# Relational graph network: degree-normalised convolutions, layer norm and relation-weighted sums

A Trainium2 kernel in raw Bass, and a series of changes to it. Each change is traced through the code, then its result is given.

The kernel runs as a sequence of blocks (`constants`, `prepare`, `build`, `parts`, `aggregate`, `convolve`, `norm_again`, `relation_table`, `relate`, `finish`) in which each engine has its own program and semaphores order the engines. In `build` the vector engine makes one-hot tiles `low` and `keys` in two alternating slots, the tensor engine multiplies them into `bank`, and the scalar engine copies the results into `a_buf`. In `relate` the tensor engine builds pairs that the scalar engine copies into `a_buf`, multiplies whole units into `unit_bank`, and `reduce_unit` on the vector engine adds the three pieces into `per_relation`. `turn_units`, `copy_turned`, `weigh` and `place` then carry these sums through `tail_bank` into `sums`. A flag selects a general path where the fast layout does not hold.

## The inputs

The reference program's inputs, by name, type and shape:

~~~text
x: float32 [6250, 64]
src: int32 [200000]
dst: int32 [200000]
edge_type_8: int32 [200000]
L0_gnn_W1_1: float32 [64, 64]
L0_gnn_W2_1: float32 [64, 64]
L0_gnn_W1_2: float32 [64, 64]
L0_gnn_W2_2: float32 [64, 64]
L1_gnn_weight_r: float32 [8, 64, 64]
~~~

## The kernel

This version passes the check below. Parts that the changes do not touch are left out, as marked.

~~~python
from contextlib import ExitStack
import concourse.bass as bass
from concourse import mybir
P = 128
F32 = mybir.dt.float32
BF16 = mybir.dt.bfloat16
F16 = mybir.dt.float16
I32 = mybir.dt.int32
U32 = mybir.dt.uint32
ALU = mybir.AluOpType
ACT = mybir.ActivationFunctionType
X = mybir.AxisListType.X
EPS = 1e-5
BANK = 512
GROUP = 8
ROW = 32
GROUP_TILES = 3
PIECES = 3
WIN = 128
MARGIN = 62
PAIR_ROW = 16
UNIT = 16
UNITS = 3
UNIT_PAIRS = UNIT // 2
# ... lines 25 to 63 left out
    def __init__(self, sem):
        self.sem, self.n = sem, 0
class Steps:
    def __init__(self, eng, count):
        self.eng, self.count = eng, count
    def did(self, instruction):
        self.count.n += 1
        instruction.then_inc(self.count.sem, 1)
    def wait(self):
        self.eng.wait_ge(self.count.sem, self.count.n)
def bcast(ap, axis, shape):
    return ap.unsqueeze(axis).broadcast_to(shape)
# ... lines 76 to 91 left out
    inverse_root(v, c, m, var, rstd, t, times)
    c.did(v.tensor_tensor(dst, dst, bcast(rstd, 2, full), ALU.mult))
    c.wait()
    c.did(v.tensor_scalar(dst, dst, 0.0, None, ALU.max))
    c.wait()
def inverse_root(v, c, m, y, r, t, times):
    v.sem_inc(m.square, 1)
    v.wait_ge(m.root, times)
    c.did(v.reciprocal(r, r))
    c.wait()
    c.did(v.tensor_tensor(t, r, r, ALU.mult))
    c.wait()
    c.did(v.tensor_tensor(t, t, y, ALU.mult))
    c.wait()
    c.did(v.tensor_scalar(t, t, -0.5, 1.5, ALU.mult, ALU.add))
    c.wait()
    c.did(v.tensor_tensor(r, r, t, ALU.mult))
    c.wait()
# ... lines 110 to 125 left out
        def _(g):
            small = dict(allow_small_or_imprecise_dtypes=True)
            g.iota(m.iota_row[:, :], pattern=[[1, BANK]], base=0, channel_multiplier=0, **small)
            g.iota(m.iota_part[:, :], pattern=[[0, 1]], base=0, channel_multiplier=1, **small)
            g.iota(m.iota_keys[:, :], pattern=[[1, z.PKEYS]], base=0, channel_multiplier=0, **small)
            g.iota(m.iota_low[:, :, :], pattern=[[1, P], [0, 12]], base=0, channel_multiplier=0,
                   **small).then_inc(made, 1)
        @block.vector
        def _(v):
            c = Steps(v, m.steps)
            v.wait_ge(made, 1)
            c.did(v.memset(m.zeros[:, :], 0.0))
            c.did(v.memset(m.ones[:, :], 1.0))
            c.did(v.memset(m.ones16[:, :, :], 1.0))
            c.did(v.tensor_scalar(m.ident[:, :], m.iota_row[:, 0:P], m.iota_part[:, 0:1], None, ALU.is_equal))
            c.did(v.tensor_scalar(m.ident16[:, :], m.iota_row[:, 0:P], m.iota_part[:, 0:1], None, ALU.is_equal))
            c.did(v.tensor_scalar(m.before[:, :], m.iota_row[:, 0:P], m.iota_part[:, 0:1], None, ALU.is_gt))
            c.wait()
def prepare(nc, z, m, d, sem):
    padded, src_in, dst_in, et_in, next_in = (sem(n) for n in (
        "padded", "src_in", "dst_in", "type_in", "next_in"))
    x_in, w_in, patterns = (sem(n) for n in ("x_in", "weights_in", "patterns"))
    fields, scr_out, rows_out, counted = (sem(n) for n in (
        "fields_ready", "scratch_written", "rows_written", "heads_hot"))
    c_made, c_copied, ct_made, ct_copied, pre_made = (sem(n) for n in (
        "counts_made", "counts_copied", "turned_counts", "turned_copied", "prefix_made"))
    starts, turned, bank_free = sem("starts_ready"), sem("tiles_turned"), sem("turn_bank_free")
    landed = [sem(f"group_rows_landed{i}") for i in range(4)]
    slots_free = sem("row_slots_free")
    bad_ready, bad_made, pad_ready = sem("bad_ready"), sem("bad_summed"), sem("pad_ready")
    pair_key_ready, pair_scr_out = sem("pair_key_ready"), sem("pair_key_written")
    pair_hot, pair_counted, pair_copied, pair_total, total_copied, pair_prefix = (sem(f"pairs_{n}") for n in (
        "hot", "counted", "copied", "total", "total_copied", "prefix"))
# ... lines 159 to 161 left out
    with ExitStack() as ctx:
        sb = lambda n, s, t: ctx.enter_context(nc.sbuf_tensor(n, s, t))
        ps = lambda n, s: ctx.enter_context(nc.psum_tensor(n, s, F32))
# ... lines 165 to 198 left out
        with nc.Block() as block:
# ... lines 200 to 227 left out
            def _(a):
# ... lines 229 to 233 left out
                a.dma_start(m.w3[:, :, :], d.w3.rearrange("r d f -> d r f")).then_inc(w_in, 16)
                a.wait_ge(m.square, 1)
                a.activation(m.stat[:, 2, :], m.stat[:, 1, :], ACT.Sqrt).then_inc(m.root, 1)
                a.wait_ge(w_in, 80)
# ... lines 238 to 260 left out
            def _(t):
# ... lines 262 to 266 left out
                t.wait_ge(c_copied, 1)
                t.transpose(p_misc[0:z.GB, 0:z.NB], cnt[:, :], m.ident[0:z.NB, 0:z.NB]).then_inc(ct_made, 1)
                t.wait_ge(ct_copied, 1)
                t.matmul(p_cnt[0:z.NB, 64:64 + z.GB], cnt_t[:, :], m.before[0:z.GB, 0:z.GB], start=True, stop=False)
# ... lines 271 to 277 left out
                t.wait_ge(pair_copied, 1)
                t.matmul(p_misc[0:z.NB, 128:128 + z.PB], pcnt[:, :], ones[:, :], start=True, stop=True).then_inc(pair_total, 1)
                t.wait_ge(total_copied, 1)
                t.matmul(p_cnt[0:z.PB, 256:256 + z.NB], m.before[0:z.PB, 0:z.PB], pcnt[:, :], start=True, stop=False)
                t.matmul(p_cnt[0:z.PB, 256:256 + z.NB], ptot[:, :], m.before[0:z.NB, 0:z.NB],
                         start=False, stop=True).then_inc(pair_prefix, 1)
                t.wait_ge(bad_ready, 1)
                t.matmul(p_misc[0:1, 256:257], bad1[:, :], m.ones[:, 0:1], start=True, stop=True).then_inc(bad_made, 1)
                for n, (f, t0, cntt) in enumerate(flat_groups):
                    if n >= 4:
# ... lines 288 to 293 left out
                for k in range(z.CT // 4):
# ... lines 295 to 297 left out
                    else:
                        t.wait_ge(bank_free, k - 3)
                    for f in range(2):
                        for j in range(4):
                            at = (f * 4 + j) * z.NB
                            mm = t.transpose(turn[(len(flat_groups) + k) % 4][:, at:at + z.NB],
                                             got[:, (k % 4) * 4 + j, f, :], m.ident[0:z.NB, 0:z.NB])
                    mm.then_inc(turned, 1)
            @block.vector
            def _(v):
# ... lines 308 to 311 left out
                c.did(v.memset(next_i[:, :], z.NP - 1))
                c.wait()
                v.sem_inc(padded, 1)
                c.did(v.memset(m.x[:, z.NB - 1, :], 0.0))
                c.wait()
                v.sem_inc(padded, 1)
                c.did(v.memset(pad[:, 0, :], 0.0))
                c.did(v.memset(pad[:, 1:3, :], -1.0))
                c.did(v.memset(ones[:, :], 1.0))
                c.did(v.memset(bad[:, :], 0.0))
                c.wait()
                v.sem_inc(pad_ready, 1)
                v.wait_ge(src_in, 32)
# ... lines 325 to 433 left out
                layernorm_relu(v, c, z, m, m.x[:, :, :], m.h[:, :, :], m.s[:, :, :], m.stat, 1)
                off = offset[:, :, :, :].rearrange("p b c t -> p b (c t)")
                for k in range(z.CT // 4):
                    v.wait_ge(turned, k + 1)
                    bank = turn[(len(flat_groups) + k) % 4]
                    half = 4 * z.NB
                    view = lambda b: b[:, :].rearrange("p (b c) -> p b c", c=z.CT)[:, :, 4 * k:4 * k + 4]
                    c.did(v.tensor_copy(view(m.low), bank[:, 0:half].rearrange("p (j b) -> p b j", j=4)))
                    c.did(v.tensor_tensor(view(m.key), bank[:, half:2 * half].rearrange("p (j b) -> p b j", j=4),
                                          off[:, :, 4 * k:4 * k + 4], ALU.subtract))
                    c.wait()
                    v.sem_inc(slots_free, 1)
                    v.sem_inc(bank_free, 1)
                c.wait()
def build(nc, z, m, d, sem):
    low_hot, key_hot, group_made, pair_copied = (sem(n) for n in (
        "low_hot", "key_hot", "group_made", "pair_copied"))
    stored = [sem(f"half_stored{i}") for i in range(2)]
    deg_made, step = sem("degrees_made"), sem("build_step")
    pairs = z.GB // 2
    half = z.GB * z.KEYS // 2
    with ExitStack() as ctx:
        sb = lambda n, s, t: ctx.enter_context(nc.sbuf_tensor(n, s, t))
        low = sb("low_hot_buf", [P, 2, P, 12], BF16)
        keys = sb("key_hot_buf", [P, 2, 12, z.KEYS], BF16)
        a_buf = sb("a_buf", [P, pairs, 2, z.KEYS], BF16)
        bank = [ctx.enter_context(nc.psum_tensor(f"pair{i}", [P, 2, BANK], F32)) for i in range(2)]
        degree = ctx.enter_context(nc.psum_tensor("degree", [P, BANK], F32))
        general = general_buffers(nc, z, ctx, "deg")
        gsem = general_run(m, sem, 0)
        with nc.Block() as block:
            @block.vector
            def _(v):
# ... lines 467 to 469 left out
                with v.Else():
                    with v.Fori(0, z.NB) as b:
                        for k in range(4):
                            v.wait_ge(group_made, z.GB * b + 4 * (k + 1))
                            v.tensor_tensor(low[:, k % 2, :, :], m.iota_low[:, :, :],
                                            bcast(m.low[:, bass.ds(z.CT * b + 12 * k, 12)], 1, [P, P, 12]),
                                            ALU.is_equal).then_inc(low_hot, 1)
                            for j in range(12):
                                ins = v.tensor_scalar(keys[:, k % 2, j, :], m.iota_keys[:, 0:z.KEYS],
                                                      m.key[:, bass.ds(z.CT * b + 12 * k + j, 1)], None, ALU.is_equal)
                                if j % GROUP_TILES == GROUP_TILES - 1:
                                    ins.then_inc(key_hot, 1)
                    v.wait_ge(deg_made, 1)
                    v.tensor_reduce(m.deg_out[:, :], degree[:, 0:z.KEYS].rearrange("p (g s) -> p s g", g=GROUP),
                                    X, ALU.add).then_inc(step, 1)
                    v.wait_ge(step, 1)
            @block.tensor
            def _(t):
# ... lines 488 to 490 left out
                with t.Else():
# ... lines 492 to 494 left out
                    def degrees_of(q):
                        for c in range(2):
                            mm = t.matmul(degree[:, 0:z.KEYS], m.ident16[:, :], a_buf[:, q, c, :],
                                          start=False, stop=False)
                        return mm
                    with t.Fori(0, z.NB) as b:
                        for q in range(pairs):
                            t.wait_ge(pair_copied, pairs * b + (q + 1))
                            for c in range(2):
                                g = 2 * q + c
                                if g % 4 == 0:
                                    t.wait_ge(low_hot, 4 * b + (g // 4 + 1))
                                t.wait_ge(key_hot, z.GB * b + (g + 1))
                                for j in range(GROUP_TILES):
                                    at = g * GROUP_TILES + j
                                    mm = t.matmul(bank[q % 2][:, c, 0:z.KEYS], low[:, at // 12 % 2, :, at % 12],
                                                  keys[:, at // 12 % 2, at % 12, :],
                                                  start=(j == 0), stop=(j == GROUP_TILES - 1))
                                mm.then_inc(group_made, 1)
                            if q >= 1:
                                t.wait_ge(pair_copied, pairs * b + (q + 2))
# ... lines 516 to 520 left out
            @block.scalar
            def _(a):
                bad = a.value_load(m.flag[0:1, 0:1], min_val=0, max_val=1024)
                with a.If(bad > 0):
                    general_scalar(a, z, m, general, gsem, "degree")
                with a.Else():
                    with a.Fori(0, z.NB) as b:
                        for q in range(pairs):
                            if q % (pairs // 2) == 0:
                                a.wait_ge(stored[q // (pairs // 2)], 16 * b + 16)
                            a.wait_ge(group_made, z.GB * b + (8 + 2 * (q + 1)))
                            a.copy(a_buf[:, q, :, :], bank[q % 2][:, :, 0:z.KEYS]).then_inc(pair_copied, 1)
            @block.gpsimd
            def _(g):
                bad = g.value_load(m.flag[0:1, 0:1], min_val=0, max_val=1024)
                with g.If(bad > 0):
                    general_gpsimd(g, z, m, d, general, gsem, "degree")
# ... lines 538 to 566 left out
def general_run(m, sem, run):
    it = Named()
    it.run = run
    it.rows = [sem(f"general_rows{run}{j}") for j in range(8 if run > 0 else 0)]
    g = m.general
    it.hot, it.index, it.used, it.summed, it.moved = g.hot, g.index, g.used, g.summed, g.moved
    it.staged, it.turned, it.placed, it.own = g.staged, g.turned, g.placed, g.own
    return it
def general_buffers(nc, z, ctx, tag):
    sb = lambda n, s, t: ctx.enter_context(nc.sbuf_tensor(f"{n}_{tag}", s, t))
    it = Named()
    it.rows = sb("general_rows", [P, 8, z.D + 1], F32)
    it.hot = sb("general_hot", [P, 8, BANK], F32)
    it.index = sb("general_index", [P, 8], U32)
    it.place = sb("general_place", [P, z.TILES], F32)
    it.sums = sb("general_sums", [z.D + 1, z.SEG * BANK], F32)
    it.stage = sb("general_stage", [z.D + 1, P], F32)
    it.acc = ctx.enter_context(nc.psum_tensor(f"general_acc_{tag}", [P, BANK], F32))
    it.turn = ctx.enter_context(nc.psum_tensor(f"general_turn_{tag}", [P, BANK], F32))
    return it
def general_width(z, kind):
    return {"degree": 1, "sum": z.D + 1, "relation": z.D}[kind]
def general_vector(v, z, m, w, s, kind):
# ... lines 590 to 600 left out
    with v.Fori(0, z.SEG) as p:
        with v.Fori(0, groups) as i:
            v.wait_ge(s.used, p * groups + i + (p0 * groups + 1))
            for j in range(8):
                ins = v.tensor_scalar(w.hot[:, j, :], m.iota_row[:, :], w.place[:, bass.ds(8 * i + j, 1)], None,
                                      ALU.is_equal)
            ins.then_inc(s.hot, 1)
        v.wait_ge(s.summed, p + (p0 + 1))
        v.tensor_copy(w.sums[0:general_width(z, kind), bass.ds(BANK * p, BANK)],
# ... lines 610 to 614 left out
    with v.Fori(0, z.NB) as b:
        v.wait_ge(s.turned, b + (b0 + 1))
        if kind == "degree":
            v.tensor_copy(m.deg_out[:, bass.ds(b, 1)], w.turn[:, 0:1]).then_inc(s.placed, 1)
        else:
            if kind == "sum":
                v.tensor_copy(m.deg_in[:, bass.ds(b, 1)], w.turn[:, z.D:z.D + 1])
            v.tensor_copy(m.s[:, bass.ds(b, 1), :].rearrange("p b f -> p (b f)"), w.turn[:, 0:z.D]).then_inc(s.placed, 1)
    v.wait_ge(s.placed, b0 + z.NB + 1)
def general_tensor(t, z, m, w, s, kind):
    groups = z.TILES // 8
    p0, b0 = s.run * z.SEG, s.run * z.NB
    R = general_width(z, kind)
# ... lines 628 to 651 left out
def general_scalar(a, z, m, w, s, kind):
    groups = z.TILES // 8
    p0, b0 = s.run * z.SEG, s.run * z.NB
    R = general_width(z, kind)
    if kind != "degree":
        index = m.src_index if kind == "sum" else m.row_index
        with a.Fori(0, z.SEG) as p:
            with a.Fori(0, groups) as i:
                a.wait_ge(s.used, p * groups + i + (p0 * groups + 1))
                a.copy(w.index[:, :], index[:, bass.ds(8 * i, 8)]).then_inc(s.index, 1)
    a.wait_ge(s.moved, (s.run + 1) * (z.SEG + 1))
    with a.Fori(0, z.NB) as b:
        a.wait_ge(s.placed, b + (b0 + 1))
        a.copy(w.stage[0:R, :], w.sums[0:R, bass.ds(P * b, P)]).then_inc(s.staged, 1)
# ... lines 666 to 679 left out
def parts(nc, z, m, d, sem, layer):
    g_ready, g_out = (sem(f"{n}{layer}") for n in ("g_ready", "g_stored"))
    full = [P, z.NB, z.D]
    with ExitStack() as ctx:
        rest = ctx.enter_context(nc.sbuf_tensor(f"rest{layer}", full, F32))
# ... lines 685 to 698 left out
            def _(a):
                if layer == 0:
                    a.wait_ge(m.square, 2)
                    a.activation(m.do[:, :], m.stat[:, 0, :], ACT.Sqrt).then_inc(m.root, 1)
            @block.sync
            def _(sp):
                bad = sp.value_load(m.flag[0:1, 0:1], min_val=0, max_val=1024)
                with sp.If(bad > 0):
                    sp.wait_ge(g_ready, 1)
                    sp.dma_start(d.g_table.rearrange("(b p) f -> p b f", p=P), m.s[:, :, :]).then_inc(g_out, 16)
                    sp.wait_ge(g_out, 16)
def aggregate(nc, z, m, d, sem, layer):
# ... lines 711 to 713 left out
    with ExitStack() as ctx:
        a_in = ctx.enter_context(nc.sbuf_tensor(f"a_in{layer}", [P, 3, z.GB * z.KEYS], BF16))
        bank = [ctx.enter_context(nc.psum_tensor(f"sums{layer}{i}", [P, BANK], F32)) for i in range(3)]
# ... lines 717 to 719 left out
        def over_blocks(eng, one):
            with eng.Fori(0, whole) as i:
                for u in range(3):
                    one(3 * i + u, i, u)
            for u in range(z.NB - 3 * whole):
                one(3 * whole + u, whole, u)
# ... lines 726 to 732 left out
                    def load(b, i, u):
                        sp.wait_ge(blocks_made, b + 1)
                        sp.nop(nofuse=True)
                        sp.dma_start(a_in[:, u, :], d.a[bass.ds(b, 1), :, :].rearrange("b p k -> (b p) k"))\
                          .then_inc(loaded[u], 16)
# ... lines 738 to 746 left out
                    def products(b, i, u):
                        t.wait_ge(loaded[u], 16 * i + 16)
                        t.wait_ge(sums_out, b + 1)
                        for k in range(z.NB):
                            mm = t.matmul(bank[u][:, 0:cols], a_in[:, u, k::z.NB], m.parts[:, k, :],
                                          start=(k == 0), stop=(k == z.NB - 1))
                        mm.then_inc(blocks_made, 1)
# ... lines 754 to 760 left out
                    def sums(b, i, u):
                        v.wait_ge(blocks_made, b + 4)
                        if layer == 0:
                            v.tensor_copy(m.deg_in[:, bass.ds(b, 1)], bank[u][:, cols - 1:cols])
                        v.tensor_reduce(m.s[:, bass.ds(b, 1), :].rearrange("p b f -> p (b f)"),
                                        bank[u][:, 0:cols - 1].rearrange("p (k f) -> p f k", k=PIECES),
                                        X, ALU.add).then_inc(sums_out, 1)
# ... lines 768 to 775 left out
            def _(a):
                bad = a.value_load(m.flag[0:1, 0:1], min_val=0, max_val=1024)
                with a.If(bad > 0):
                    general_scalar(a, z, m, general, gsem, "sum")
                if layer == 0:
                    a.wait_ge(m.square, 3)
                    a.activation(m.di[:, :], m.stat[:, 0, :], ACT.Sqrt).then_inc(m.root, 1)
            @block.gpsimd
            def _(g):
                bad = g.value_load(m.flag[0:1, 0:1], min_val=0, max_val=1024)
                with g.If(bad > 0):
                    general_gpsimd(g, z, m, d, general, gsem, "sum")
CHUNK = 7
HALVES = ((0, 4), (4, 3))
def convolve(nc, z, m, d, sem, layer):
# ... lines 791 to 793 left out
    with ExitStack() as ctx:
        sb = lambda n, s: ctx.enter_context(nc.sbuf_tensor(n, s, F32))
# ... lines 796 to 798 left out
        tb = [ctx.enter_context(nc.psum_tensor(f"uv_turn{layer}{i}", [P, BANK], F32)) for i in range(2)]
        ob = [ctx.enter_context(nc.psum_tensor(f"conv_out{layer}{i}", [P, BANK], F32)) for i in range(2)]
# ... lines 801 to 806 left out
                    def did(ins):
                        nonlocal own
                        own += 1
                        ins.then_inc(step, 1)
                        v.wait_ge(step, i * steps + own)
# ... lines 812 to 848 left out
            def _(a):
                with a.Fori(0, z.NB // CHUNK) as i:
                    for h, (b0, n) in enumerate(HALVES):
                        a.wait_ge(turned, 2 * i + (h + 3))
                        a.copy(uvt[h][:, :], tb[h][:, 0:n * P]).then_inc(uvt_ready, 1)
def norm_again(nc, z, m, d, sem):
# ... lines 855 to 857 left out
    with ExitStack() as ctx:
        sb = lambda n, s: ctx.enter_context(nc.sbuf_tensor(n, s, F32))
# ... lines 860 to 862 left out
        turn = [[ctx.enter_context(nc.psum_tensor(f"pair_turn{f}{i}", [P, BANK], F32)) for i in range(banks)]
                for f in range(2)]
        with nc.Block() as block:
            @block.gpsimd
            def _(g):
                g.wait_ge(m.pair_rows_out, 32)
                for b in range(z.PAIR_BLOCKS):
                    g.indirect_dma_start(got[:, b, :, :].rearrange("p f e -> p (f e)"), None,
                                         d.pair_rows.rearrange("r f e -> r (f e)"),
                                         bass.IndirectOffsetOnAxis(ap=m.pair_row[:, b:b + 1], axis=0)).then_inc(landed, 16)
                g.iota(offset[:, :], pattern=[[z.PKEYS, z.PAIR_BLOCKS * z.PB]], base=z.PKEYS * z.PB * z.PAIR_BLOCK,
                       channel_multiplier=0, allow_small_or_imprecise_dtypes=True).then_inc(patterns, 1)
            @block.tensor
            def _(t):
                t.wait_ge(landed, 16 * z.PAIR_BLOCKS)
                for f in range(2):
                    for b in range(z.PAIR_BLOCKS):
                        mm = t.transpose(turn[f][b // per][:, b % per * z.PB:(b % per + 1) * z.PB], got[:, b, f, :],
                                         m.ident[0:z.PB, 0:z.PB])
                mm.then_inc(turned, 1)
            @block.vector
            def _(v):
                c = Steps(v, m.steps)
                layernorm_relu(v, c, z, m, m.x[:, :, :], m.h[:, :, :], m.s[:, :, :], m.stat, 4)
                split(v, c, z, m, m.h[:, :, :], rest[:, :, :])
                v.wait_ge(turned, 1)
                v.wait_ge(patterns, 1)
                n = z.PAIR_BLOCKS * z.PB
# ... lines 891 to 898 left out
            def _(a):
                a.wait_ge(m.square, 4)
                a.activation(m.stat[:, 2, :], m.stat[:, 1, :], ACT.Sqrt).then_inc(m.root, 1)
def relation_table(nc, z, m, d, sem):
# ... lines 903 to 905 left out
    RF = z.R * z.D
    with ExitStack() as ctx:
        sb = lambda n, s: ctx.enter_context(nc.sbuf_tensor(n, s, F32))
# ... lines 909 to 911 left out
        tb = [ctx.enter_context(nc.psum_tensor(f"h_turn{i}", [P, BANK], F32)) for i in range(2)]
        bank = [ctx.enter_context(nc.psum_tensor(f"table{i}", [P, BANK], F32)) for i in range(4)]
        with nc.Block() as block:
            @block.tensor
            def _(t):
                for s, n in ((turned, 2), (ht_ready, 2), (by_scalar, 2), (by_vector, 1)):
                    t.sem_inc(s, n)
                with t.Fori(0, z.NB // CHUNK) as i:
                    for h, (b0, n) in enumerate(HALVES):
# ... lines 921 to 923 left out
                        for j in range(n):
                            mm = t.transpose(tb[h][0:z.D, j * P:(j + 1) * P], hs[h][:, j, :], m.ident[:, :])
                        mm.then_inc(turned, 1)
                    for h, (b0, n) in enumerate(HALVES):
                        t.wait_ge(ht_ready, 2 * i + (h + 3))
                        for j in range(n):
                            at = b0 + j
                            if at % 2 == 0:
                                t.wait_ge(by_scalar, 4 * i + (at // 2 + 1))
                            else:
                                t.wait_ge(by_vector, 3 * i + (at // 2 + 1))
                            t.matmul(bank[at % 4][:, 0:RF], ht[h][:, j * P:(j + 1) * P],
                                     m.w3[:, :, :].rearrange("d r f -> d (r f)"), start=True, stop=True
                                     ).then_inc(block_made, 1)
            @block.scalar
            def _(a):
                with a.Fori(0, z.NB // CHUNK) as i:
                    for h, (b0, n) in enumerate(HALVES):
                        a.wait_ge(turned, 2 * i + (h + 1))
                        a.copy(hs[h][:, :, :], m.h[:, bass.ds(CHUNK * i + b0, n), :]).then_inc(staged, 1)
                    for h, (b0, n) in enumerate(HALVES):
                        a.wait_ge(stored[h], 16 * i + 16)
                        for j in range(n):
                            if (b0 + j) % 2 == 0:
                                a.wait_ge(block_made, CHUNK * i + (b0 + j + 1))
                                a.copy(tab[h][:, j, :], bank[(b0 + j) % 4][:, 0:RF]).then_inc(by_scalar, 1)
            @block.vector
            def _(v):
                with v.Fori(0, z.NB // CHUNK) as i:
                    for h, (b0, n) in enumerate(HALVES):
                        v.wait_ge(turned, 2 * i + (h + 3))
                        v.tensor_copy(ht[h][:, :], tb[h][0:z.D, 0:n * P]).then_inc(ht_ready, 1)
                    for h, (b0, n) in enumerate(HALVES):
# ... lines 957 to 962 left out
            def _(sp):
# ... lines 964 to 966 left out
                with sp.Fori(0, z.NB // CHUNK) as i:
                    for h, (b0, n) in enumerate(HALVES):
# ... lines 969 to 971 left out
                        sp.nop(nofuse=True)
                        sp.dma_start(table[:, bass.ds(CHUNK * i + b0, n), :], tab[h][:, :, :]).then_inc(stored[h], 16)
                for h in range(2):
                    sp.wait_ge(stored[h], 16 * (z.NB // CHUNK + 1))
GATHERS = 8
SLOTS = 4
BATCH = 4
def relate(nc, z, m, d, sem):
# ... lines 980 to 986 left out
    span = z.STEP * (GATHERS - 1) + WIN
    PAIRS = UNITS * UNIT_PAIRS
    BATCHES = PAIRS // BATCH
    NEW = UNITS * UNIT
    DCOL = z.STEP * SLOTS * GATHERS * z.ITERS + 2 * P
    parts_cols = PIECES * z.D
    assert SLOTS * GATHERS * z.STEP == P and z.DENSE + P // 2 + span <= DCOL
    assert DCOL + NEW * z.ITERS <= z.SEG * BANK and z.PAIR_BLOCK % CHUNK == 0
    with ExitStack() as ctx:
        sb = lambda n, s, t: ctx.enter_context(nc.sbuf_tensor(n, s, t))
        general = general_buffers(nc, z, ctx, "relation")
        index = sb("relate_index", [P, SLOTS, GATHERS], U32)
        flat = general.hot[:, :, :].rearrange("p a b -> p (a b)")
# ... lines 1000 to 1012 left out
        bank = [ctx.enter_context(nc.psum_tensor(f"window{i}", [P, BANK], F32)) for i in range(2)]
        pair_bank = [ctx.enter_context(nc.psum_tensor(f"pair_bank{i}", [P, 2, BANK], F32)) for i in range(2)]
# ... lines 1015 to 1017 left out
        with nc.Block() as block:
            @block.scalar
            def _(a):
# ... lines 1021 to 1023 left out
                with a.Else():
                    def next_index(i, k):
                        a.copy(index[:, k, :], m.row_index[:, bass.ds(GATHERS * (SLOTS * i + k), GATHERS)])\
                         .then_inc(index_ready, 1)
                    def copy_pairs(i, first, last):
                        for p in range(first, last):
                            a.wait_ge(pair_made, PAIRS * i + (p + 1))
                            at = p % UNIT_PAIRS * z.PKEYS
                            a.copy(a_buf[p // UNIT_PAIRS % UNITS][:, at:at + z.PKEYS].rearrange("p (c k) -> p c k", c=2),
                                   pair_bank[p % 2][:, :, 0:z.KEYS]).then_inc(pair_copied, 1)
                    def buffer_free(i, u):
                        a.wait_ge(unit_used, UNITS * i + u)
                    def copy_turned(i):
                        a.wait_ge(units_turned, i + 1)
                        a.copy(turned_sums, tail_bank[0:z.D, 0:UNITS * P]).then_inc(turned_copied, 1)
                    def place(i):
                        a.wait_ge(weighted, i + 1)
                        a.copy(sums[:, bass.ds(NEW * i + (DCOL - NEW), NEW)],
                               tail_bank[0:z.D, UNITS * P:UNITS * P + NEW]).then_inc(dense_placed, 1)
                    for k in range(SLOTS):
                        next_index(0, k)
                    copy_pairs(0, 0, UNIT_PAIRS)
                    with a.Fori(0, z.ITERS) as i:
                        buffer_free(i, 1)
                        copy_pairs(i, UNIT_PAIRS, 2 * UNIT_PAIRS)
                        copy_turned(i)
                        a.wait_ge(used, SLOTS * i + 3)
                        next_index(i + 1, 0)
                        buffer_free(i, 2)
                        copy_pairs(i, 2 * UNIT_PAIRS, 2 * UNIT_PAIRS + BATCH)
                        a.wait_ge(used, SLOTS * i + 4)
                        next_index(i + 1, 1)
                        copy_pairs(i, 2 * UNIT_PAIRS + BATCH, 3 * UNIT_PAIRS)
                        place(i)
                        a.wait_ge(used, SLOTS * i + 5)
                        next_index(i + 1, 2)
                        buffer_free(i, 3)
                        copy_pairs(i, 3 * UNIT_PAIRS, 4 * UNIT_PAIRS)
                        a.wait_ge(used, SLOTS * i + 6)
                        next_index(i + 1, 3)
                    copy_turned(z.ITERS)
                    place(z.ITERS)
                    a.wait_ge(added, SLOTS * z.ITERS + 2)
                    a.wait_ge(dense_placed, z.ITERS + 2)
                    a.copy(sums[:, DCOL - P // 2:DCOL], sums[:, z.DENSE - P // 2 + MARGIN:z.DENSE + MARGIN])\
                     .then_inc(dense_placed, 1)
                    a.wait_ge(dense_placed, z.ITERS + 3)
                    for first, last, at in ((0, z.PAIR_BLOCK, MARGIN), (z.PAIR_BLOCK, z.NB, DCOL - z.DENSE)):
                        with a.Fori(first // CHUNK, last // CHUNK) as i:
                            for h, (b0, n) in enumerate(HALVES):
                                a.wait_ge(turned, 2 * i + (h + 1))
                                a.copy(stage[h], sums[:, bass.ds(P * (CHUNK * i + b0) + at, n * P)])\
                                 .then_inc(staged, 1)
            @block.gpsimd
            def _(g):
# ... lines 1079 to 1081 left out
                with g.Else():
                    table = d.t_table.rearrange("n r f -> (n r) f")
                    with g.Fori(0, z.ITERS) as i:
                        for k in range(SLOTS):
                            g.wait_ge(index_ready, SLOTS * i + (k + 1))
                            g.nop(nofuse=True)
                            for j in range(GATHERS):
# ... lines 1089 to 1092 left out
            def _(v):
# ... lines 1094 to 1096 left out
                with v.Else():
                    def pair_hots(i, n):
                        at = PAIRS * i + (z.PB // 2 + BATCH * n)
                        v.tensor_tensor(low[:, n % 2, :, :], m.iota_low[:, :, 0:BATCH],
                                        bcast(m.pair_low[:, bass.ds(at, BATCH)], 1, [P, P, BATCH]), ALU.is_equal)
                        for j in range(BATCH):
                            ins = v.tensor_scalar(keys[:, n % 2, j, :], m.iota_keys[:, :],
                                                  m.pair_key[:, bass.ds(at + j, 1)], None, ALU.is_equal)
                        ins.then_inc(batch_made, 1)
                    def batch(i, n):
                        v.wait_ge(pair_made, PAIRS * i + BATCH * (n - 1))
                        pair_hots(i, n)
                    def window_hots(i, k):
                        v.wait_ge(used, SLOTS * i + (k + 1))
                        v.tensor_tensor(hot[:, k % 2, :, :], bcast(m.iota_row[:, 0:WIN], 1, [P, GATHERS, WIN]),
                                        bcast(m.in_window[:, bass.ds(GATHERS * (SLOTS * i + k), GATHERS)], 2,
                                              [P, GATHERS, WIN]), ALU.is_equal).then_inc(hot_ready, 1)
                    def add_window(i, k):
                        v.wait_ge(used, SLOTS * i + (k + 3))
                        v.wait_ge(added, SLOTS * i + (k + 2))
                        at = sums[:, bass.ds(z.STEP * GATHERS * (SLOTS * i + k), span)]
                        v.tensor_tensor(at, bank[k % 2][0:z.D, 0:span], at, ALU.add).then_inc(added, 1)
                    def reduce_unit(i, u):
                        v.wait_ge(unit_used, UNITS * i + (u + 3))
                        if u == 0:
                            v.wait_ge(units_turned, i + 1)
                        v.tensor_reduce(per_relation[:, u, :],
                                        unit_bank[:, 0:parts_cols].rearrange("p (k f) -> p f k", k=PIECES),
                                        X, ALU.add).then_inc(unit_reduced, 1)
                    v.memset(sums[:, 0:DCOL - P // 2], 0.0).then_inc(added, 2)
                    v.memset(per_relation[:, :, :], 0.0).then_inc(unit_reduced, 1)
                    pair_hots(0, 0)
                    pair_hots(0, 1)
                    batch(0, 2)
# ... lines 1131 to 1149 left out
                    with v.Fori(0, z.NB // CHUNK) as i:
                        for h, (b0, n) in enumerate(HALVES):
                            v.wait_ge(turned, 2 * i + (h + 3))
                            v.tensor_copy(m.s[:, bass.ds(CHUNK * i + b0, n), :],
                                          tb[h][:, 0:n * z.D].rearrange("p (b f) -> p b f", b=n)).then_inc(placed, 1)
            @block.tensor
            def _(t):
# ... lines 1157 to 1159 left out
                with t.Else():
                    def build_pair(i, p):
                        if p % BATCH == 0:
                            t.wait_ge(batch_made, BATCHES * i + (p // BATCH + 1))
                        t.wait_ge(pair_copied, PAIRS * i + (p + 1))
                        for c in range(2):
                            mm = t.matmul(pair_bank[p % 2][:, c, 0:z.KEYS], low[:, p // BATCH % 2, :, p % BATCH],
                                          keys[:, p // BATCH % 2, p % BATCH, c * z.KEYS:(c + 1) * z.KEYS],
                                          start=True, stop=True)
                        mm.then_inc(pair_made, 1)
                    def build_under_use(i, u, first, last):
                        if first == 0:
                            t.wait_ge(unit_reduced, UNITS * i + (u + 1))
                        each = -(-z.NB // UNIT_PAIRS)
                        for q in range(first, last):
                            build_pair(i, (u + 1) * UNIT_PAIRS + q)
                            if q == 0:
                                t.wait_ge(pair_copied, PAIRS * i + ((u + 1) * UNIT_PAIRS + 2))
                            for k in range(q * each, min((q + 1) * each, z.NB)):
                                mm = t.matmul(unit_bank[:, 0:parts_cols], a_buf[u][:, k::z.NB],
                                              m.parts[:, k, 0:parts_cols], start=(k == 0), stop=(k == z.NB - 1))
                        if last == UNIT_PAIRS:
                            mm.then_inc(unit_used, 1)
                    def sum_group(i, k):
                        t.wait_ge(added, SLOTS * i + (k + 1))
                        t.nop(nofuse=True)
                        t.matmul(bank[k % 2][0:z.D, 0:span], m.zeros[0:1, 0:z.D], m.zeros[0:1, 0:span],
                                 start=True, stop=False)
                        t.wait_ge(hot_ready, SLOTS * i + (k + 1))
                        t.wait_ge(rows_in[k], 16 * GATHERS * i + 16 * GATHERS)
                        t.nop(nofuse=True)
                        for j in range(GATHERS):
                            mm = t.matmul(bank[k % 2][0:z.D, z.STEP * j:z.STEP * j + WIN], rows[:, k, j, :],
                                          hot[:, k % 2, j, :], start=False, stop=(j == GATHERS - 1))
                        mm.then_inc(used, 1)
                    def turn_units(i):
                        t.wait_ge(unit_reduced, UNITS * i + 1)
                        t.nop(nofuse=True)
                        t.wait_ge(dense_placed, i + 1)
                        t.nop(nofuse=True)
                        for u in range(UNITS):
                            mm = t.transpose(tail_bank[0:z.D, u * P:(u + 1) * P], per_relation[:, u, :], m.ident[:, :])
                        mm.then_inc(units_turned, 1)
                    def weigh(i):
                        t.wait_ge(turned_copied, i + 1)
                        t.nop(nofuse=True)
                        for r in range(z.R):
                            mm = t.matmul(tail_bank[0:z.D, UNITS * P:UNITS * P + NEW], m.w3[:, r, :],
                                          turned_sums[:, r::z.R], start=(r == 0), stop=(r == z.R - 1))
                        mm.then_inc(weighted, 1)
                    t.sem_inc(used, 2)
                    t.sem_inc(pair_copied, 2)
# ... lines 1212 to 1227 left out
                    weigh(z.ITERS)
                    t.wait_ge(added, SLOTS * z.ITERS + 2)
                    t.sem_inc(turned, 2)
                    t.sem_inc(placed, 2)
                    with t.Fori(0, z.NB // CHUNK) as i:
                        for h, (b0, n) in enumerate(HALVES):
# ... lines 1234 to 1236 left out
                            for j in range(n):
                                mm = t.transpose(tb[h][:, j * z.D:(j + 1) * z.D], stage[h][:, j * P:(j + 1) * P],
                                                 m.ident[0:z.D, 0:z.D])
                            mm.then_inc(turned, 1)
def finish(nc, z, m, d, sem):
    ready, out_sem = sem("out_ready"), sem("out_stored")
# ... lines 1243 to 1267 left out
        def _(sp):
            sp.wait_ge(ready, 1)
            sp.dma_start(d.out[0:(z.NB - 1) * P, :].rearrange("(b p) f -> p b f", p=P),
                         m.s[:, 0:z.NB - 1, :]).then_inc(out_sem, 16)
            sp.dma_start(d.out[(z.NB - 1) * P:z.N, :], m.s[0:rem, z.NB - 1, :]).then_inc(out_sem, 16)
            sp.wait_ge(out_sem, 32)
def program(nc, x, src, dst, etype, w1_1, w2_1, w1_2, w2_2, w3, out, stop=None):
    z = sizes(x.shape[0], src.shape[0], x.shape[1], w3.shape[0])
    dram = lambda n, s, t: nc.dram_tensor(n, s, t, kind="Internal").ap()
# ... lines 1277 to 1293 left out
    with ExitStack() as ctx:
        sb = lambda n, s, t: ctx.enter_context(nc.sbuf_tensor(n, s, t))
        sem = lambda n: ctx.enter_context(nc.semaphore(n))
# ... lines 1297 to 1300 left out
        m.pair_rows_out = sem("pair_rows_written")
        m.square, m.root = sem("square_ready"), sem("root_ready")
        m.x = sb("x", nodes, F32)
        m.h = sb("h", nodes, F32)
        m.s = sb("s", nodes, F32)
        m.low = sb("low", [P, z.NB * z.CT], BF16)
        m.key = sb("key", [P, z.NB * z.CT], F32)
        m.row_index = sb("row_index", [P, z.TILES], U32)
        m.src_index = sb("src_index", [P, z.TILES], U32)
        m.in_window = sb("in_window", [P, z.TILES], F32)
        m.tile_base = sb("tile_base", [P, z.TILES], F32)
        m.deg_out = sb("deg_out", [P, z.NB], F32)
        m.deg_in = sb("deg_in", [P, z.NB], F32)
# ... lines 1314 to 1330 left out
        def later():
            m.parts = sb("parts", [P, z.NB, PIECES * z.D + 1], BF16)
            m.pair_low = sb("pair_low", [P, z.PAIR_BLOCKS * z.PB + 2 * UNIT_PAIRS], BF16)
            m.pair_key = sb("pair_keys", [P, z.PAIR_BLOCKS * z.PB + 2 * UNIT_PAIRS], F32)
# ... lines 1335 to 1353 left out
_INS = ["x", "src", "dst", "edge_type_8", "L0_gnn_W1_1", "L0_gnn_W2_1", "L0_gnn_W1_2", "L0_gnn_W2_2",
        "L1_gnn_weight_r"]
def kernel(**inputs):
# ... lines 1357 to 1361 left out
    for name in _INS:
        a = np.ascontiguousarray(inputs[name])
        arrays[f"in_{name}"] = a
        args.append(nc.dram_tensor(f"in_{name}", a.shape, mybir.dt.from_np(a.dtype), kind="ExternalInput").ap())
    args.append(nc.dram_tensor("out", inputs["x"].shape, F32, kind="ExternalOutput").ap())
# ... lines 1367 to 1369 left out
~~~

## The check

Each version is built for the chip and then run in the instruction-level simulator with its race detector on. The run must end, and the outputs must be finite and agree with the reference within bounds. A version can fail by a data race (a PSUM bank conflict among them), a semaphore race, a deadlock, NaN or inf, wrong values, a read of memory that it has not written, or a refusal by the build. The simulator fills memory that was never written with NaN and refuses most reads of bytes that still belong to an earlier tile.

## Change 1, to the kernel above

~~~diff
--- before.py
+++ after.py
@@ -1168,8 +1168,9 @@
                                           start=True, stop=True)
                         mm.then_inc(pair_made, 1)
                     def build_under_use(i, u, first, last):
-                        if first == 0:
-                            t.wait_ge(unit_reduced, UNITS * i + (u + 1))
+                        if first == 0 and u != 1:
+                            t.wait_ge(unit_reduced, UNITS * i + (1 if u == 0 else 2))
+                        at = u % 2 * parts_cols
                         each = -(-z.NB // UNIT_PAIRS)
                         for q in range(first, last):
                             build_pair(i, (u + 1) * UNIT_PAIRS + q)
~~~

In `build_under_use` the wait on `unit_reduced` is dropped for `u == 1` and lowered for `u == 2`, and a column offset `at` is computed from `u`. Two things are to be checked: whether unit 1's matmuls overwrite `unit_bank[:, 0:parts_cols]` only after `reduce_unit` has read unit 0's sums, and whether unit 2's matmuls do so only after unit 1's sums have been read.

`reduce_unit(i, 0)` reads `unit_bank[:, 0:parts_cols]` once unit 0's last matmul has raised `unit_used`, and on completion it brings `unit_reduced` to 3i + 2: one from the memset of `per_relation` and 3i + 1 reductions. The tensor engine used to await that value before unit 1. In front of unit 1's first matmul `build_under_use` now awaits `batch_made` at 6i + 5 and `pair_copied` at 24i + 18. The second is two from `t.sem_inc(pair_copied, 2)` plus the copies of pairs 0 to 15. The first comes from `pair_hots` behind `pair_made` at 24i + 12. The second counts pairs built by the end of unit 0; the first counts batches of one-hot tiles, and the vector engine makes this one, `batch(i, 4)`, ahead of `reduce_unit(i, 0)`; `reduce_unit` raises neither.

The offset `at` enters no matmul, so unit 1 still writes `unit_bank[:, 0:parts_cols]`, starting with `start=(k == 0)`. The tensor engine therefore writes the columns and bank that the vector engine is reading for unit 0, unordered.

Unit 2 awaits 3i + 2, which is unit 0's reduction, where unit 1's needs 3i + 3. That is the same fault one unit later, so unit 1's is met first.

Verdict: it fails with a data race.

Result: the version failed with a data race.

~~~text
PsumBankConflict: PSUM bank conflict (core 0): DVE READ(general_turn_relation) and the earlier PE WRITE(general_turn_relation) both use PSUM bank 1, partitions 0-31, and nothing orders them: the earlier instruction is PE instruction #8677 and engine DVE is only synchronized with PE instructions through #8659. Two engines may not access one 2048-byte PSUM bank within the same 32-partition quadrant at the same time, reads included and whether or not their bytes overlap (here partitions 0-127 on PE and 0-127 on DVE): the bank is one single-ported RAM per partition and the hardware does not arbitrate. On trn2 the NEFF runs to completion and NRT reports TRAINIUM_NC_ERROR_TYPE_PSUM_COLLISION (NRT_EXEC_COMPLETED_WITH_ERR, code 1004), a colliding read can return corrupted data and a colliding Activation or DVE write is mostly dropped; measured for every pairing of a PE write, an Activation read or write and a DVE read or write in one block, clean across quadrants and across banks. Order the two with a semaphore wait, or put them on different banks. (neuron-cc's scheduler fences such pairs, in a pass concourse does not run; Tile serializes the accesses to each PSUM bank.)
[cut]
~~~

## Change 2, to the kernel above

~~~diff
--- before.py
+++ after.py
@@ -1195,8 +1195,6 @@
                     def turn_units(i):
                         t.wait_ge(unit_reduced, UNITS * i + 1)
                         t.nop(nofuse=True)
-                        t.wait_ge(dense_placed, i + 1)
-                        t.nop(nofuse=True)
                         for u in range(UNITS):
                             mm = t.transpose(tail_bank[0:z.D, u * P:(u + 1) * P], per_relation[:, u, :], m.ident[:, :])
                         mm.then_inc(units_turned, 1)
~~~

The change removes from `turn_units` the wait on `dense_placed` and the `nop` after it. Two things are to be checked: whether `weigh` rewrites its columns of `tail_bank` only after the previous `place` has read them, and whether the transposes of `turn_units` and the copy in `place` access `tail_bank` without conflict.

`weigh(i)` starts after `t.wait_ge(turned_copied, i + 1)`, which `copy_turned(i)` raises. On the scalar engine `copy_turned(i)` stands in trip i, and `place(i - 1)` stands in trip i - 1, before it. The Trainium skill's PSUM page calls the ScalarE queue strict FIFO, so `place(i - 1)` has read columns `UNITS * P:UNITS * P + NEW` before `weigh(i)` writes them.

`turn_units(i)` still waits for `unit_reduced` at 3i + 1: the memset's one and 3i reductions, the last being `reduce_unit(i - 1, 2)`. That reduction awaits unit 2's matmuls through `unit_used`. In that unit's call of `build_under_use`, so ahead of `turn_units(i)` on the tensor engine, `build_pair` for p = 31 waits for `pair_copied` at 24(i - 1) + 32. Two of these come from `t.sem_inc(pair_copied, 2)`, so pairs up to 29 of that trip are copied. The scalar engine copies pairs 24 to 31 in `copy_pairs(i, 3 * UNIT_PAIRS, 4 * UNIT_PAIRS)`, after `place(i)` of the same trip. `place(i - 1)` is thus finished before the transposes begin, and `place(i)` follows them through `units_turned`, `turned_copied` and `weighted`.

Verdict: it passes the check.

Result: the version passed the check.

## Change 3, on top of change 2

~~~diff
--- before.py
+++ after.py
@@ -990,7 +990,7 @@
     NEW = UNITS * UNIT
     DCOL = z.STEP * SLOTS * GATHERS * z.ITERS + 2 * P
     parts_cols = PIECES * z.D
-    assert SLOTS * GATHERS * z.STEP == P and z.DENSE + P // 2 + span <= DCOL
+    assert SLOTS * GATHERS * z.STEP == P and span + z.DENSE + P // 2 <= DCOL - P // 2 - NEW + NEW
     assert DCOL + NEW * z.ITERS <= z.SEG * BANK and z.PAIR_BLOCK % CHUNK == 0
     with ExitStack() as ctx:
         sb = lambda n, s, t: ctx.enter_context(nc.sbuf_tensor(n, s, t))
@@ -1118,10 +1118,9 @@
                         v.tensor_tensor(at, bank[k % 2][0:z.D, 0:span], at, ALU.add).then_inc(added, 1)
                     def reduce_unit(i, u):
                         v.wait_ge(unit_used, UNITS * i + (u + 3))
-                        if u == 0:
-                            v.wait_ge(units_turned, i + 1)
+                        at = u % 2 * parts_cols
                         v.tensor_reduce(per_relation[:, u, :],
-                                        unit_bank[:, 0:parts_cols].rearrange("p (k f) -> p f k", k=PIECES),
+                                        unit_bank[:, at:at + parts_cols].rearrange("p (k f) -> p f k", k=PIECES),
                                         X, ALU.add).then_inc(unit_reduced, 1)
                     v.memset(sums[:, 0:DCOL - P // 2], 0.0).then_inc(added, 2)
                     v.memset(per_relation[:, :, :], 0.0).then_inc(unit_reduced, 1)
@@ -1168,15 +1167,16 @@
                                           start=True, stop=True)
                         mm.then_inc(pair_made, 1)
                     def build_under_use(i, u, first, last):
-                        if first == 0:
-                            t.wait_ge(unit_reduced, UNITS * i + (u + 1))
+                        if first == 0 and u != 1:
+                            t.wait_ge(unit_reduced, UNITS * i + (1 if u == 0 else 2))
+                        at = u % 2 * parts_cols
                         each = -(-z.NB // UNIT_PAIRS)
                         for q in range(first, last):
                             build_pair(i, (u + 1) * UNIT_PAIRS + q)
                             if q == 0:
                                 t.wait_ge(pair_copied, PAIRS * i + ((u + 1) * UNIT_PAIRS + 2))
                             for k in range(q * each, min((q + 1) * each, z.NB)):
-                                mm = t.matmul(unit_bank[:, 0:parts_cols], a_buf[u][:, k::z.NB],
+                                mm = t.matmul(unit_bank[:, at:at + parts_cols], a_buf[u][:, k::z.NB],
                                               m.parts[:, k, 0:parts_cols], start=(k == 0), stop=(k == z.NB - 1))
                         if last == UNIT_PAIRS:
                             mm.then_inc(unit_used, 1)
@@ -1200,6 +1200,7 @@
                         mm.then_inc(units_turned, 1)
                     def weigh(i):
                         t.wait_ge(turned_copied, i + 1)
+                        t.wait_ge(dense_placed, i + 1)
                         t.nop(nofuse=True)
                         for r in range(z.R):
                             mm = t.matmul(tail_bank[0:z.D, UNITS * P:UNITS * P + NEW], m.w3[:, r, :],
~~~

The change alternates units between two column ranges of `unit_bank`, relaxes the `unit_reduced` waits, drops the `units_turned` wait, adds a `dense_placed` wait to `weigh` and rewrites an assertion. Two things are to be checked: whether each range of `unit_bank` is rewritten only after `reduce_unit` has read it, and whether `reduce_unit` overwrites `per_relation` only after `turn_units` has read it.

Units 0 and 2 use columns from 0, unit 1 those from `parts_cols`. Unit 0 waits for `unit_reduced` at 3i + 1, which covers every reduction of the trip before, unit 1's included; unit 2 waits for 3i + 2, unit 0's reduction. By columns, each range is read before it is rewritten.

The banks decide otherwise. `general_buffers` takes two PSUM banks, `bank` two and `pair_bank` four: all eight, so `unit_bank` is a single bank. The Trainium skill's PSUM page forbids a TensorE write and a VectorE read in one bank and quadrant at once, even at disjoint columns. `reduce_unit(i, 0)` starts when unit 0 raises `unit_used`. In unit 1 `build_under_use` awaits `batch_made` at 6i + 5 and `pair_copied` at 24i + 18, counts that no reduction raises. Its writes meet the read.

For `per_relation`, the transposes report through `units_turned`, which `reduce_unit` no longer awaits; `unit_used` covers tensor instructions only through unit 0's last matmul. The loop that places `turn_units` before or after that matmul is left out; the bank conflict fails the version either way.

Verdict: it fails with a data race.

Result: the version failed with a data race.

~~~text
PsumBankConflict: PSUM bank conflict (core 0): DVE READ(general_turn_relation) and the earlier PE WRITE(general_turn_relation) both use PSUM bank 1, partitions 0-31, and nothing orders them: the earlier instruction is PE instruction #8676 and engine DVE is only synchronized with PE instructions through #8656. Two engines may not access one 2048-byte PSUM bank within the same 32-partition quadrant at the same time, reads included and whether or not their bytes overlap (here partitions 0-127 on PE and 0-127 on DVE): the bank is one single-ported RAM per partition and the hardware does not arbitrate. On trn2 the NEFF runs to completion and NRT reports TRAINIUM_NC_ERROR_TYPE_PSUM_COLLISION (NRT_EXEC_COMPLETED_WITH_ERR, code 1004), a colliding read can return corrupted data and a colliding Activation or DVE write is mostly dropped; measured for every pairing of a PE write, an Activation read or write and a DVE read or write in one block, clean across quadrants and across banks. Order the two with a semaphore wait, or put them on different banks. (neuron-cc's scheduler fences such pairs, in a pass concourse does not run; Tile serializes the accesses to each PSUM bank.)
[cut]
~~~

## Change 4, to the kernel above

~~~diff
--- before.py
+++ after.py
@@ -448,6 +448,7 @@
 def build(nc, z, m, d, sem):
     low_hot, key_hot, group_made, pair_copied = (sem(n) for n in (
         "low_hot", "key_hot", "group_made", "pair_copied"))
+    distance_made, scalar_hot = sem("key_distance_made"), sem("scalar_key_hot")
     stored = [sem(f"half_stored{i}") for i in range(2)]
     deg_made, step = sem("degrees_made"), sem("build_step")
     pairs = z.GB // 2
@@ -457,6 +458,8 @@
         low = sb("low_hot_buf", [P, 2, P, 12], BF16)
         keys = sb("key_hot_buf", [P, 2, 12, z.KEYS], BF16)
         a_buf = sb("a_buf", [P, pairs, 2, z.KEYS], BF16)
+        scalar_tiles = ((2 * GROUP_TILES - 1, 4 * GROUP_TILES - 1), (4 * GROUP_TILES - 1,))
+        distance = sb("key_distance", [P, 2, z.KEYS], BF16)
         bank = [ctx.enter_context(nc.psum_tensor(f"pair{i}", [P, 2, BANK], F32)) for i in range(2)]
         degree = ctx.enter_context(nc.psum_tensor("degree", [P, BANK], F32))
         general = general_buffers(nc, z, ctx, "deg")
@@ -475,9 +478,11 @@
                                             bcast(m.low[:, bass.ds(z.CT * b + 12 * k, 12)], 1, [P, P, 12]),
                                             ALU.is_equal).then_inc(low_hot, 1)
                             for j in range(12):
+                                if j in scalar_tiles[k % 2]:
+                                    continue
                                 ins = v.tensor_scalar(keys[:, k % 2, j, :], m.iota_keys[:, 0:z.KEYS],
                                                       m.key[:, bass.ds(z.CT * b + 12 * k + j, 1)], None, ALU.is_equal)
-                                if j % GROUP_TILES == GROUP_TILES - 1:
+                                if j % GROUP_TILES == GROUP_TILES - 1 or j + 1 in scalar_tiles[k % 2]:
                                     ins.then_inc(key_hot, 1)
                     v.wait_ge(deg_made, 1)
                     v.tensor_reduce(m.deg_out[:, :], degree[:, 0:z.KEYS].rearrange("p (g s) -> p s g", g=GROUP),
~~~

In `build` the change adds two semaphores, a `distance` buffer and a table `scalar_tiles`, and the vector loop skips the tiles listed there and moves their `key_hot` increments one tile earlier. Two things are to be checked: whether `key_hot` still rises once per group as the tensor engine counts it, and whether every tile of `keys` is written for its block before a matmul reads it.

`GROUP_TILES` is 3, so `scalar_tiles` is ((5, 11), (11,)). For even `k` the increments of `key_hot` fall on j = 2, 4, 8 and 10; for odd `k` on j = 2, 5, 8 and 10. That is four for each `k` and sixteen for a block, as the tensor engine counts with `t.wait_ge(key_hot, z.GB * b + (g + 1))`. The counting holds.

The `continue` leaves three tiles of `keys` without the vector engine's write: `keys[:, 0, 5, :]`, `keys[:, 0, 11, :]` and `keys[:, 1, 11, :]`. The scalar block's fast path issues `a.copy(a_buf[:, q, :, :], ...)` and nothing into `keys`; the diff gives `distance`, `distance_made` and `scalar_hot` no instruction.

In block 0, group 1 waits for `key_hot` at 2, which tile 4 supplies. Its matmuls take `at` = 3, 4 and 5, and the third reads `keys[:, 0, 5, :]`. `keys` is allocated on entry to `build`, after `prepare` has released its buffers, so these bytes hold no value of `keys` and can still belong to an earlier tile. The read is refused there, before tile 11 is reached; a chip would multiply stale bytes into the sums.

Verdict: it reads memory that it has not written, or goes out of bounds.

Result: the version read memory that it had not written, or went out of bounds.

~~~text
RuntimeError: Attempt to read data for sbuf tensor key_hot_buf (id: 74) accessed memory that's potentially conflicting with
  - src_low (line 163, 
~~~

## Change 5, to the kernel above

~~~diff
--- before.py
+++ after.py
@@ -315,6 +315,7 @@
                 c.did(v.memset(m.x[:, z.NB - 1, :], 0.0))
                 c.wait()
                 v.sem_inc(padded, 1)
+                c.did(v.memset(m.key[:, z.NB * z.CT:], -1.0))
                 c.did(v.memset(pad[:, 0, :], 0.0))
                 c.did(v.memset(pad[:, 1:3, :], -1.0))
                 c.did(v.memset(ones[:, :], 1.0))
@@ -437,7 +438,7 @@
                     v.wait_ge(turned, k + 1)
                     bank = turn[(len(flat_groups) + k) % 4]
                     half = 4 * z.NB
-                    view = lambda b: b[:, :].rearrange("p (b c) -> p b c", c=z.CT)[:, :, 4 * k:4 * k + 4]
+                    view = lambda b: b[:, 0:z.NB * z.CT].rearrange("p (b c) -> p b c", c=z.CT)[:, :, 4 * k:4 * k + 4]
                     c.did(v.tensor_copy(view(m.low), bank[:, 0:half].rearrange("p (j b) -> p b j", j=4)))
                     c.did(v.tensor_tensor(view(m.key), bank[:, half:2 * half].rearrange("p (j b) -> p b j", j=4),
                                           off[:, :, 4 * k:4 * k + 4], ALU.subtract))
@@ -448,6 +449,7 @@
 def build(nc, z, m, d, sem):
     low_hot, key_hot, group_made, pair_copied = (sem(n) for n in (
         "low_hot", "key_hot", "group_made", "pair_copied"))
+    distance_made, scalar_hot = sem("key_distance_made"), sem("scalar_key_hot")
     stored = [sem(f"half_stored{i}") for i in range(2)]
     deg_made, step = sem("degrees_made"), sem("build_step")
     pairs = z.GB // 2
@@ -457,6 +459,8 @@
         low = sb("low_hot_buf", [P, 2, P, 12], BF16)
         keys = sb("key_hot_buf", [P, 2, 12, z.KEYS], BF16)
         a_buf = sb("a_buf", [P, pairs, 2, z.KEYS], BF16)
+        scalar_tiles = (2 * GROUP_TILES - 1, 4 * GROUP_TILES - 1)
+        distance = sb("key_distance", [P, 2, z.KEYS], BF16)
         bank = [ctx.enter_context(nc.psum_tensor(f"pair{i}", [P, 2, BANK], F32)) for i in range(2)]
         degree = ctx.enter_context(nc.psum_tensor("degree", [P, BANK], F32))
         general = general_buffers(nc, z, ctx, "deg")
@@ -475,9 +479,11 @@
                                             bcast(m.low[:, bass.ds(z.CT * b + 12 * k, 12)], 1, [P, P, 12]),
                                             ALU.is_equal).then_inc(low_hot, 1)
                             for j in range(12):
+                                if j in scalar_tiles:
+                                    continue
                                 ins = v.tensor_scalar(keys[:, k % 2, j, :], m.iota_keys[:, 0:z.KEYS],
                                                       m.key[:, bass.ds(z.CT * b + 12 * k + j, 1)], None, ALU.is_equal)
-                                if j % GROUP_TILES == GROUP_TILES - 1:
+                                if j % GROUP_TILES == GROUP_TILES - 1 or j + 1 in scalar_tiles:
                                     ins.then_inc(key_hot, 1)
                     v.wait_ge(deg_made, 1)
                     v.tensor_reduce(m.deg_out[:, :], degree[:, 0:z.KEYS].rearrange("p (g s) -> p s g", g=GROUP),
@@ -505,6 +511,8 @@
                                 if g % 4 == 0:
                                     t.wait_ge(low_hot, 4 * b + (g // 4 + 1))
                                 t.wait_ge(key_hot, z.GB * b + (g + 1))
+                                if g % 4 == 1:
+                                    t.wait_ge(scalar_hot, 4 * b + (g // 4 + 1))
                                 for j in range(GROUP_TILES):
                                     at = g * GROUP_TILES + j
                                     mm = t.matmul(bank[q % 2][:, c, 0:z.KEYS], low[:, at // 12 % 2, :, at % 12],
@@ -524,8 +532,20 @@
                 with a.If(bad > 0):
                     general_scalar(a, z, m, general, gsem, "degree")
                 with a.Else():
+                    def keys_of(b, k):
+                        for i, j in enumerate(scalar_tiles):
+                            ins = a.activation(distance[:, i, :], m.iota_keys[:, 0:z.KEYS], ACT.Abs,
+                                               bias=m.key[:, bass.ds(z.CT * b + 12 * k + j, 1)], scale=-1.0)
+                        ins.then_inc(distance_made, 1)
+                        a.wait_ge(group_made, z.GB * b + 4 * (k + 1))
+                        a.wait_ge(distance_made, 4 * b + (k + 1))
+                        a.activation(keys[:, k % 2, scalar_tiles[0]::scalar_tiles[1] - scalar_tiles[0], :],
+                                     distance[:, :, :], ACT.Relu, bias=m.ones[:, 0:1], scale=-1.0).then_inc(scalar_hot, 1)
+                    keys_of(0, 0)
                     with a.Fori(0, z.NB) as b:
                         for q in range(pairs):
+                            if q % 2 == 0:
+                                keys_of(b, q // 2 + 1)
                             if q % (pairs // 2) == 0:
                                 a.wait_ge(stored[q // (pairs // 2)], 16 * b + 16)
                             a.wait_ge(group_made, z.GB * b + (8 + 2 * (q + 1)))
@@ -1304,7 +1324,7 @@
         m.h = sb("h", nodes, F32)
         m.s = sb("s", nodes, F32)
         m.low = sb("low", [P, z.NB * z.CT], BF16)
-        m.key = sb("key", [P, z.NB * z.CT], F32)
+        m.key = sb("key", [P, z.NB * z.CT + 12], F32)
         m.row_index = sb("row_index", [P, z.TILES], U32)
         m.src_index = sb("src_index", [P, z.TILES], U32)
         m.in_window = sb("in_window", [P, z.TILES], F32)
~~~

The change has the scalar engine build two of every twelve `keys` tiles through `distance`, with new semaphores and twelve padding columns in `m.key`. Two things are to be checked: whether the `group_made` wait in `keys_of` can always be met and keeps `keys` from being rewritten before its matmuls have read it, and whether `distance` is rewritten only after the `Relu` activation has read it.

Inside the loop `keys_of(b, q // 2 + 1)` runs at even q and waits for `group_made` at `z.GB * b + 4 * (k + 1)`, which is z.GB·b + 8 + 2q. The copy of pair q - 1, just before it on the scalar engine, awaited the same value. The vector engine awaits this same count before it rewrites slot `k % 2`, so the matmuls that read the slot are done. This wait can be met and protects `keys`.

`distance` has two rows, one for each tile of a call, and serves every call. In `keys_of(0, 0)` the two `ACT.Abs` activations write it, `distance_made` reaches 1, and the `ACT.Relu` activation reads `distance[:, :, :]` and raises `scalar_hot`. The next call, `keys_of(0, 1)`, opens with an `ACT.Abs` into `distance[:, 0, :]`. Its waits on `group_made` and `distance_made` come after both writes, and the scalar engine never awaits `scalar_hot`. The Trainium skill's ScalarE page says that back-to-back ACTIVATEs overlap by about 93 ns, so issue order does not finish the `Relu` first. The write to `distance` is unordered against that read.

Verdict: it fails with a data race.

Result: the version failed with a data race.

~~~text
RaceCondition: Single-core race (core 0)
WRITE(key_distance) without proper synchronization with prior op READ(key_distance) which is Activation instruction #11, but this WRITE is only synchronized with Activation instructions through #10.
Prior Instruction I-1643 : ACT Activation wait:S[key_distance_made]>=1 out=[dt.bfloat16@key_hot_buf_set+1960:[[9408, 128], [2352, 2], [1, 392]]] in=[dt.bfloat16@key_distance_set:[[784, 128], [1, 784]], dt.float32@ones_set:[[1, 128], [1, 1]], -1, 0] func=ActivationFunctionType.Relu  update:S[scalar_key_hot]++1
Current Instruction I-1657 : ACT Activation out=[dt.bfloat16@key_distance_set:[[784, 128], [1, 392]]] in=[dt.float16@iota_keys_set:[[784, 128], [1, 392]], dt.float32@key_set:R[Activation_tmp_1655][[2364, 128], [1, 1]], -1, 0] func=ActivationFunctionType.Abs 
~~~
